# Two-layer block: gated recurrence, routed attention, causal attention and channel mixing

A Trainium2 kernel in Tile, and a series of changes to it. Each change is traced through the code, then its result is given.

The input has T = 2048 rows and D = 256 columns, so `NT` is 16 and `NQ` is 4. For each batch entry the first layer normalizes and transposes x, picks four of sixteen heads with a router, runs a gated recurrence with `DVE.tensor_tensor_scan` and computes full attention for the chosen heads; the second layer computes causal attention for four groups of four heads and then a channel mix. Attention runs in blocks of 512 queries: `maxima0` or `maxima1` finds the score maxima of one block while `in_turn` interleaves the `attend0` or `attend1` of the block before it. Scores go through PSUM pool `psc`, ACT writes `Exp` of them into SBUF tiles of tag `p`, and `weigh` multiplies those with `v` one step later. The scheduler derives waits from reads and writes of the tiles, and a slot is reused only when all readers of its tile are done.

## The inputs

The reference program's inputs, by name, type and shape:

~~~text
L0_attn_x: float32 [4, 2048, 256]
L0_attn_Wa: float32 [256, 256]
L0_attn_Wx: float32 [256, 256]
L0_attn_ba: float32 [256]
L0_attn_bx: float32 [256]
L0_attn_Lam: float32 [256]
L0_ffn_Wq: float32 [256, 1024]
L0_ffn_bq: float32 [1024]
L0_ffn_Wk: float32 [256, 1024]
L0_ffn_bk: float32 [1024]
L0_ffn_Wv: float32 [256, 1024]
L0_ffn_bv: float32 [1024]
L0_ffn_Wr: float32 [256, 16]
L0_ffn_br: float32 [16]
L0_ffn_Wo: float32 [256, 256]
L0_ffn_bo: float32 [256]
L1_attn_W_q: float32 [256, 256]
L1_attn_b_q: float32 [256]
L1_attn_W_k: float32 [256, 256]
L1_attn_b_k: float32 [256]
L1_attn_W_v: float32 [256, 256]
L1_attn_b_v: float32 [256]
L1_attn_W_o: float32 [256, 256]
L1_attn_b_o: float32 [256]
L1_ffn_W_r: float32 [256, 256]
L1_ffn_W_k: float32 [256, 256]
L1_ffn_W_v: float32 [256, 256]
L1_ffn_mu_r: float32 [256]
L1_ffn_mu_k: float32 [256]
~~~

## The kernel

This version passes the check below.

~~~python
import math
from contextlib import ExitStack
import concourse.bass as bass
import concourse.tile as tile
from concourse import mybir
from concourse.masks import make_identity
from concourse._compat import with_exitstack
FP = mybir.dt.float32
U32 = mybir.dt.uint32
AF = mybir.ActivationFunctionType
ALU = mybir.AluOpType
AX = mybir.AxisListType
P = 128
QB = 512
EPS = 1e-5
MASKED = -1e30
def in_turn(*streams):
    live = [s for s in streams if s is not None]
    while live:
        live = [s for s in live if next(s, StopIteration) is not StopIteration]
@with_exitstack
def two_layers(ctx: ExitStack, tc: tile.TileContext, x, Wa, Wx, ba, bx, Lam,
               Wq, bq, Wk, bk, Wv, bv, Wr, br, Wo, bo,
               Wq1, bq1, Wk1, bk1, Wv1, bv1, Wo1, bo1,
               W_r, W_k, W_v, mu_r, mu_k, out):
    nc = tc.nc
    PE, ACT, DVE, POOL, SP = nc.tensor, nc.scalar, nc.vector, nc.gpsimd, nc.sync
    B, T, D = x.shape
    assert D == 2 * P and T % 1024 == 0
    NT = T // P
    NQ = T // QB
    NH, NA, DH = 16, 4, 64
    NG, DH1 = 4, 16
    SC0 = 1.0 / math.sqrt(DH)
    SC1 = 1.0 / math.sqrt(DH1)
    const = ctx.enter_context(tc.tile_pool(name="const", bufs=1))
    big = ctx.enter_context(tc.tile_pool(name="big", bufs=5))
    half = ctx.enter_context(tc.tile_pool(name="half", bufs=6))
    pex = ctx.enter_context(tc.tile_pool(name="pex", bufs=4))
    c4 = ctx.enter_context(tc.tile_pool(name="c4", bufs=4))
    c2 = ctx.enter_context(tc.tile_pool(name="c2", bufs=3))
    hw = ctx.enter_context(tc.tile_pool(name="hw", bufs=2))
    sm = ctx.enter_context(tc.tile_pool(name="sm", bufs=2))
    psc = ctx.enter_context(tc.tile_pool(name="psc", bufs=3, space=bass.MemoryType.PSUM))
    pms = ctx.enter_context(tc.tile_pool(name="pms", bufs=2, space=bass.MemoryType.PSUM))
    def big_tile(name):
        return big.tile([P, 2 * T], FP, tag="big", name=name)
    def half_tile(name):
        return half.tile([P, T], FP, tag="half", name=name)
    def c4_tile(name):
        return c4.tile([P, 2, QB], FP, tag="c4", name=name)
    def c2_tile(name):
        return c2.tile([P, QB], FP, tag="c2", name=name)
    def score_tile(name):
        return psc.tile([P, 2, QB], FP, tag="sc", name=name)
    def bank(name):
        return pms.tile([P, QB], FP, tag="ms", name=name)
    def load_x(b):
        t = big_tile(f"x_{b}").rearrange("p (n d) -> p n d", d=D)
        src = x[b].rearrange("(n p) d -> p n d", p=P)
        for q in range(NQ):
            SP.dma_start(t[:, 4 * q:4 * q + 4, :], src[:, 4 * q:4 * q + 4, :])
        return t
    x_next = load_x(0)
    ident = const.tile([P, P], FP, tag="ident", name="ident")
    make_identity(nc, ident)
    mean_w = const.tile([P, P], FP, tag="mean_w", name="mean_w")
    POOL.memset(mean_w, 1.0 / T)
    cmask = const.tile([P, P], FP, tag="cmask", name="cmask")
    cmaskT = const.tile([P, P], FP, tag="cmaskT", name="cmaskT")
    for m, sign in ((cmask, 1), (cmaskT, -1)):
        POOL.memset(m, 0.0)
        POOL.affine_select(out=m, in_=m, compare_op=ALU.is_ge, fill=MASKED, base=0,
                           pattern=[[-sign, P]], channel_multiplier=sign)
    eps_c = const.tile([P, 1], FP, tag="eps", name="eps_c")
    POOL.memset(eps_c, EPS)
    one_c = const.tile([P, 1], FP, tag="one", name="one_c")
    POOL.memset(one_c, 1.0)
    def load_w(w, name, pool=None, tag=None):
        cols = w.shape[1]
        t = (pool or const).tile([P, 2, cols], FP, tag=tag or name, name=name)
        ACT.dma_start(t, w.rearrange("(c p) f -> p c f", p=P))
        return t
    def load_row(v, name):
        t = const.tile([P, v.shape[0]], FP, tag=name, name=name)
        ACT.dma_start(t, v.partition_broadcast(P))
        return t
    wa, wx = load_w(Wa, "wa"), load_w(Wx, "wx")
    rows = c4.tile([14, P], FP, tag="c4", name="rows")
    POOL.memset(rows, 0.0)
    for i, v in enumerate((ba, bx, Lam, mu_r, mu_k)):
        ACT.dma_start(rows[2 * i:2 * i + 2, :], v.rearrange("(c p) -> c p", p=P))
    ACT.dma_start(rows[10:14, :].rearrange("g (j s) -> g j s", s=32)[:, :, 0:DH1],
                  bq1.rearrange("(g j d) -> g j d", j=4, d=DH1))
    rowk = c4.tile([NG, P], FP, tag="c4", name="rowk")
    POOL.memset(rowk, 0.0)
    POOL.memset(rowk.rearrange("g (j s) -> g j s", s=32)[:, :, DH1:DH1 + 1], 1.0)
    ACT.dma_start(rowk.rearrange("g (j s) -> g j s", s=32)[:, :, 0:DH1],
                  bk1.rearrange("(g j d) -> g j d", j=4, d=DH1))
    cols = const.tile([P, 18], FP, tag="cols", name="cols")
    pv = bank("ps_cols")
    PE.transpose(pv[:, 0:14], rows, ident[:14, :14])
    PE.transpose(pv[:, 14:18], rowk, ident[:NG, :NG])
    DVE.tensor_copy(cols, pv[:, 0:18])
    ba_c, bx_c, mu_rc, mu_kc = cols[:, 0:2], cols[:, 2:4], cols[:, 6:8], cols[:, 8:10]
    bq1_c, bk1_c = cols[:, 10:14], cols[:, 14:18]
    a_c = const.tile([P, 2], FP, tag="a_c", name="a_c")
    ACT.activation(a_c, cols[:, 4:6], AF.Sigmoid)
    omm = const.tile([P, 4], FP, tag="omm", name="omm")
    DVE.tensor_scalar(omm, cols[:, 6:10], -1.0, 1.0, ALU.mult, ALU.add)
    omm_r, omm_k = omm[:, 0:2], omm[:, 2:4]
    wr, br_b = load_w(Wr, "wr"), load_row(br, "br_b")
    wo, bo_b = load_w(Wo, "wo"), load_row(bo, "bo_b")
    def padded(w, name):
        n = load_w(w, name + "_n", c4, "c4")
        t = const.tile([P, 2, NG * P], FP, tag=name, name=name)
        POOL.memset(t, 0.0)
        for c in range(2):
            POOL.tensor_copy(t[:, c, :].rearrange("p (h s) -> p h s", s=32)[:, :, 0:DH1],
                             n[:, c, :].rearrange("p (h d) -> p h d", d=DH1))
        return t
    wq1, wk1 = padded(Wq1, "wq1"), padded(Wk1, "wk1")
    wv1, bv1_b = load_w(Wv1, "wv1"), load_row(bv1, "bv1_b")
    wo1 = const.tile([P, NG, D], FP, tag="wo1", name="wo1")
    POOL.memset(wo1, 0.0)
    wo1_v = Wo1.rearrange("(g j d) e -> j d g e", j=4, d=DH1)
    for j in range(4):
        ACT.dma_start(wo1[32 * j:32 * j + DH1, :, :], wo1_v[j])
    bo1_b = load_row(bo1, "bo1_b")
    def transposed(w, name):
        n = load_w(w, name + "_n", c4, "c4")
        t = const.tile([P, 2, D], FP, tag=name, name=name)
        ps = bank("ps_" + name).rearrange("p (c d) -> p c d", c=2)
        for c in range(2):
            for d in range(2):
                PE.transpose(ps[:, c, d * P:(d + 1) * P], n[:, d, c * P:(c + 1) * P], ident)
        DVE.tensor_copy(t, ps)
        return t
    w_rT, w_kT, w_vT = transposed(W_r, "w_rT"), transposed(W_k, "w_kT"), transposed(W_v, "w_vT")
    nms = []
    for i in range(2):
        nm = const.tile([P, 4, P], FP, tag=f"nm{i}", name=f"nm{i}")
        POOL.memset(nm, 0.0)
        nms.append(nm)
    def normed_T(xt, name):
        st = sm.tile([P, NT, 6], FP, tag="st", name=f"st_{name}")
        mv = sm.tile([P, NT, 2], FP, tag="mv", name=f"mv_{name}")
        for t in range(NT):
            DVE.bn_stats(st[:, t, :], xt[:, t, :])
            DVE.bn_aggr(mv[:, t, :], st[:, t, :])
        rs = sm.tile([P, NT], FP, tag="rs", name=f"rs_{name}")
        ACT.activation(rs, mv[:, :, 1:2].rearrange("p n o -> p (n o)"), AF.Sqrt, bias=eps_c)
        DVE.reciprocal(rs, rs)
        xT = big_tile(f"xT_{name}").rearrange("p (c t) -> p c t", c=2)
        for q in range(NQ):
            xn = c4_tile(f"xn_{name}_{q}").rearrange("p a (b d) -> p (a b) d", d=D)
            for i in range(4):
                t = 4 * q + i
                DVE.tensor_scalar(xn[:, i, :], xt[:, t, :], mv[:, t, 0:1], rs[:, t:t + 1],
                                  ALU.subtract, ALU.mult)
            for c in range(2):
                ps = bank(f"ps_xT_{name}_{q}_{c}")
                for i in range(4):
                    PE.transpose(ps[:, i * P:(i + 1) * P], xn[:, i, c * P:(c + 1) * P], ident)
                (ACT.copy if c == 0 else DVE.tensor_copy)(xT[:, c, q * QB:(q + 1) * QB], ps)
        return xT
    def recurrence(b, xT):
        at, bt, y = (big_tile(f"{n}_{b}").rearrange("p (c t) -> p c t", c=2) for n in ("at", "bt", "y"))
        for w, bias, dst in ((wa, ba_c, at), (wx, bx_c, bt)):
            for h in range(2):
                for q in range(NQ):
                    ps = bank(f"ps_g_{b}")
                    for c in range(2):
                        PE.matmul(ps, lhsT=w[:, c, h * P:(h + 1) * P], rhs=xT[:, c, q * QB:(q + 1) * QB],
                                  start=(c == 0), stop=(c == 1))
                    ACT.activation(dst[:, h, q * QB:(q + 1) * QB], ps, AF.Sigmoid, bias=bias[:, h:h + 1])
        for h in range(2):
            ACT.activation(at[:, h, :], at[:, h, :], AF.Exp, scale=-math.log(8.0))
            DVE.tensor_scalar(at[:, h, :], at[:, h, :], a_c[:, h:h + 1], None, ALU.mult)
            POOL.tensor_tensor(bt[:, h, :], bt[:, h, :], xT[:, h, :], ALU.mult)
            POOL.tensor_tensor(y[:, h, :], at[:, h, :], at[:, h, :], ALU.mult)
        for h in range(2):
            ACT.activation(y[:, h, :], y[:, h, :], AF.Sqrt, bias=one_c, scale=-1.0)
            POOL.tensor_tensor(bt[:, h, :], bt[:, h, :], y[:, h, :], ALU.mult)
            DVE.tensor_tensor_scan(y[:, h, :], at[:, h, :], bt[:, h, :], 0.0, ALU.mult, ALU.add)
        return y
    def choose(b, xT):
        s = sm.tile([P, 2], FP, tag="xsum", name=f"xsum_{b}")
        DVE.tensor_reduce(s, xT, AX.X, ALU.add)
        ws = sm.tile([P, 2, NH], FP, tag="ws", name=f"ws_{b}")
        ps = bank(f"ps_r_{b}")
        for c in range(2):
            DVE.tensor_scalar(ws[:, c, :], wr[:, c, :], s[:, c:c + 1], None, ALU.mult)
        for c in range(2):
            PE.matmul(ps[:, 0:NH], lhsT=mean_w, rhs=ws[:, c, :], start=(c == 0), stop=(c == 1))
        dist = sm.tile([P, NH], FP, tag="dist", name=f"dist_{b}")
        DVE.tensor_tensor(dist, ps[:, 0:NH], br_b, ALU.add)
        m = sm.tile([P, 4], FP, tag="gm", name=f"gm_{b}")
        DVE.tensor_reduce(m[:, 0:1], dist, AX.X, ALU.max, negate=True)
        ACT.activation(dist, dist, AF.Exp, bias=m[:, 0:1])
        DVE.tensor_reduce(m[:, 1:2], dist, AX.X, ALU.add)
        DVE.reciprocal(m[:, 1:2], m[:, 1:2])
        DVE.tensor_scalar(dist, dist, m[:, 1:2], None, ALU.mult)
        top = sm.tile([P, 8], FP, tag="top", name=f"top_{b}")
        idx = sm.tile([P, 8], U32, tag="idx", name=f"idx_{b}")
        DVE.max(top, dist)
        DVE.max_index(idx, top, dist)
        g = sm.tile([P, 5], FP, tag="g", name=f"g_{b}")
        DVE.tensor_scalar(m[:, 2:3], top[:, 0:1], -1.0, None, ALU.mult)
        ACT.activation(g[:, 0:NA], top[:, 0:NA], AF.Exp, bias=m[:, 2:3])
        ACT.activation(g[:, 4:5], m[:, 2:3], AF.Exp)
        DVE.tensor_reduce(m[:, 3:4], g[:, 0:NA], AX.X, ALU.add)
        DVE.tensor_scalar(g[:, 4:5], g[:, 4:5], float(NH - NA), m[:, 3:4], ALU.mult, ALU.add)
        DVE.reciprocal(g[:, 4:5], g[:, 4:5])
        DVE.tensor_scalar(g[:, 0:NA], g[:, 0:NA], g[:, 4:5], None, ALU.mult)
        heads = []
        wq_v, wk_v, wv_v = (w.rearrange("(c p) f -> p c f", p=P) for w in (Wq, Wk, Wv))
        for k in range(NA):
            h = nc.values_load(idx[0:1, k:k + 1], engines=[mybir.EngineType.SP],
                               min_val=0, max_val=NH - 1)
            sel = bass.ds(h * DH, DH)
            wqk = hw.tile([P, 2, P], FP, tag="wqk", name=f"wqk_{b}_{k}")
            wv_ = hw.tile([P, 2, DH], FP, tag="wv", name=f"wv_{b}_{k}")
            bqk = hw.tile([P, 1], FP, tag="bqk", name=f"bqk_{b}_{k}", bufs=4)
            bv_ = hw.tile([P, DH], FP, tag="bv", name=f"bv_{b}_{k}")
            SP.dma_start(wqk[:, :, 0:DH], wq_v[:, :, sel])
            SP.dma_start(wqk[:, :, DH:P], wk_v[:, :, sel])
            SP.dma_start(wv_, wv_v[:, :, sel])
            SP.dma_start(bqk[0:DH, :], bq[sel].rearrange("(d o) -> d o", o=1))
            SP.dma_start(bqk[DH:P, :], bk[sel].rearrange("(d o) -> d o", o=1))
            SP.dma_start(bv_, bv[sel].partition_broadcast(P))
            heads.append((wqk, wv_, bqk, bv_, g[:, k:k + 1]))
        return heads
    def project0(b, k, xT, head):
        wqk, wv_, bqk, bv_, g = head
        qT, kT = half_tile(f"q0_{b}_{k}"), half_tile(f"k0_{b}_{k}")
        v = half_tile(f"v0_{b}_{k}").rearrange("p (n f) -> p n f", f=P)
        POOL.memset(kT[DH:DH + 1, :], 1.0)
        POOL.memset(v[:, :, DH:P], 1.0)
        for q in range(NQ):
            blk = slice(q * QB, (q + 1) * QB)
            ps = bank(f"ps_qk_{b}_{k}_{q}")
            for c in range(2):
                PE.matmul(ps, lhsT=wqk[:, c, :], rhs=xT[:, c, blk], start=(c == 0), stop=(c == 1))
            DVE.tensor_scalar(qT[0:DH, blk], ps[0:DH, :], bqk[0:DH, :], g[0:DH, :], ALU.add, ALU.mult)
            DVE.tensor_scalar(kT[0:DH, blk], ps[DH:P, :], bqk[DH:P, :], g[DH:P, :], ALU.add, ALU.mult)
        DVE.tensor_scalar(bv_, bv_, g, None, ALU.mult)
        for q in range(NT // 8):
            ps = bank(f"ps_v_{b}_{k}_{q}").rearrange("p (n d) -> p n d", d=DH)
            for i in range(8):
                t = 8 * q + i
                for c in range(2):
                    PE.matmul(ps[:, i, :], lhsT=xT[:, c, t * P:(t + 1) * P], rhs=wv_[:, c, :],
                              start=(c == 0), stop=(c == 1))
            DVE.scalar_tensor_tensor(v[:, 8 * q:8 * q + 8, 0:DH], ps, g,
                                     bv_.unsqueeze(1).to_broadcast([P, 8, DH]), ALU.mult, ALU.add)
        return qT, kT, v
    def maxima0(b, k, q, qT, kT):
        mx = sm.tile([P, 4, T // 1024], FP, tag="mx0", name=f"mx0_{b}_{k}_{q}")
        for t in range(4):
            qs = slice(q * QB + t * P, q * QB + (t + 1) * P)
            for kk in range(T // 1024):
                s = score_tile(f"m0_{b}_{k}_{q}")
                for i in range(2):
                    k0 = kk * 1024 + i * QB
                    PE.matmul(s[:, i, :], lhsT=qT[0:DH, qs], rhs=kT[0:DH, k0:k0 + QB], start=True, stop=True)
                DVE.tensor_reduce(mx[:, t, kk:kk + 1], s, AX.XY, ALU.max)
                yield
        nm = sm.tile([P, 4], FP, tag="nm0", name=f"nm0_{b}_{k}_{q}")
        DVE.tensor_reduce(nm, mx, AX.X, ALU.max, negate=True)
        ps = bank(f"ps_nm0_{b}_{k}_{q}")
        for t in range(4):
            PE.matmul(ps[0:1, t * P:(t + 1) * P], lhsT=nm[:, t:t + 1], rhs=ident, start=True, stop=True)
        DVE.tensor_copy(qT[DH:DH + 1, q * QB:(q + 1) * QB], ps[0:1, :])
    def attend0(b, k, q, qT, kT, v, vals):
        blk = slice(q * QB, (q + 1) * QB)
        acc = bank(f"acc0_{b}_{k}_{q}")
        def weigh(i, p):
            for j in range(2):
                t = 2 * i + j
                PE.matmul(acc, lhsT=v[:, t, :], rhs=p[:, j, :], start=(t == 0), stop=(t == NT - 1))
        before = None
        for i in range(NT // 2):
            s = score_tile(f"s0_{b}_{k}_{q}")
            for j in range(2):
                t = 2 * i + j
                PE.matmul(s[:, j, :], lhsT=kT[0:DH + 1, t * P:(t + 1) * P], rhs=qT[0:DH + 1, blk],
                          start=True, stop=True)
            p = pex.tile([P, 2, QB], FP, tag="p", name=f"p0_{b}_{k}_{q}")
            ACT.activation(p, s, AF.Exp, scale=SC0)
            if before is not None:
                weigh(*before)
            before = (i, p)
            yield
        weigh(*before)
        r0 = DH * (k % 2)
        rd = c2_tile(f"rd0_{b}_{k}_{q}")
        DVE.reciprocal(rd[r0:r0 + DH, :], acc[DH:P, :])
        DVE.tensor_tensor(vals[r0:r0 + DH, k // 2, blk], acc[0:DH, :], rd[r0:r0 + DH, :], ALU.mult)
    def project1(b, g, xT):
        qT, kT = half_tile(f"q1_{b}_{g}"), half_tile(f"k1_{b}_{g}")
        v = half_tile(f"v1_{b}_{g}").rearrange("p (n h s) -> p n h s", h=4, s=32)
        POOL.memset(v[:, :, :, DH1:32], 1.0)
        for q in range(NQ):
            blk = slice(q * QB, (q + 1) * QB)
            for w, bias, dst in ((wq1, bq1_c, qT), (wk1, bk1_c, kT)):
                ps = bank(f"ps_qk1_{b}_{g}_{q}")
                for c in range(2):
                    PE.matmul(ps, lhsT=w[:, c, g * P:(g + 1) * P], rhs=xT[:, c, blk],
                              start=(c == 0), stop=(c == 1))
                DVE.tensor_scalar(dst[:, blk], ps, bias[:, g:g + 1], None, ALU.add)
        bias = bv1_b[:, g * 64:(g + 1) * 64].rearrange("p (h d) -> p h d", d=DH1)
        for q in range(NT // 8):
            ps = bank(f"ps_v1_{b}_{g}_{q}")
            for i in range(8):
                t = 8 * q + i
                for c in range(2):
                    PE.matmul(ps[:, i * 64:(i + 1) * 64], lhsT=xT[:, c, t * P:(t + 1) * P],
                              rhs=wv1[:, c, g * 64:(g + 1) * 64], start=(c == 0), stop=(c == 1))
            DVE.tensor_tensor(v[:, 8 * q:8 * q + 8, :, 0:DH1],
                              ps.rearrange("p (n h d) -> p n h d", h=4, d=DH1),
                              bias.unsqueeze(1).to_broadcast([P, 8, 4, DH1]), ALU.add)
        return qT, kT, v
    def maxima1(b, g, q, qT, kT):
        mx = sm.tile([P, 4, 4, q + 1], FP, tag="mx1", name=f"mx1_{b}_{g}_{q}",
                     padded_shape=[P, 4, 4, NQ])
        for t in range(4):
            qs = slice(q * QB + t * P, q * QB + (t + 1) * P)
            for kc in range(q + 1):
                n = (t + 1) * P if kc == q else QB
                ss = [score_tile(f"m1_{b}_{g}_{q}_{i}") for i in range(2)]
                for j in range(4):
                    r = slice(32 * j, 32 * j + 32)
                    PE.matmul(ss[j // 2][:, j % 2, 0:n], lhsT=qT[r, qs], rhs=kT[r, kc * QB:kc * QB + n],
                              start=True, stop=True)
                for i, s in enumerate(ss):
                    if kc == q:
                        DVE.tensor_tensor(s[:, :, n - P:n], s[:, :, n - P:n],
                                          cmask.unsqueeze(1).to_broadcast([P, 2, P]), ALU.add)
                    DVE.tensor_reduce(mx[:, t, 2 * i:2 * i + 2, kc:kc + 1], s[:, :, 0:n], AX.X, ALU.max)
                yield
        nm = nms[q % 2]
        DVE.tensor_reduce(nm.rearrange("p t (h s) -> p t h s", s=32)[:, :, :, DH1:DH1 + 1], mx,
                          AX.X, ALU.max, negate=True)
        ps = bank(f"ps_nm1_{b}_{g}_{q}")
        for t in range(4):
            PE.transpose(ps[:, t * P:(t + 1) * P], nm[:, t, :], ident)
        blk = slice(q * QB, (q + 1) * QB)
        DVE.tensor_tensor(qT[:, blk], ps, qT[:, blk], ALU.add)
    def attend1(b, g, q, qT, kT, v, vals):
        acc = bank(f"acc1_{b}_{g}_{q}")
        last = 4 * q + 3
        def weigh(t, c0, ps):
            for j in range(4):
                PE.matmul(acc[32 * j:32 * j + 32, c0:QB], lhsT=v[:, t, j, :], rhs=ps[j // 2][:, j % 2, c0:QB],
                          start=(t == 0), stop=(t == last))
        before = None
        for t in range(last + 1):
            c0 = max(t - 4 * q, 0) * P
            ss = [score_tile(f"s1_{b}_{g}_{q}_{i}") for i in range(2)]
            for j in range(4):
                r = slice(32 * j, 32 * j + 32)
                PE.matmul(ss[j // 2][:, j % 2, c0:QB], lhsT=kT[r, t * P:(t + 1) * P],
                          rhs=qT[r, q * QB + c0:(q + 1) * QB], start=True, stop=True)
            ps = []
            for i in range(2):
                if t >= 4 * q:
                    DVE.tensor_tensor(ss[i][:, :, c0:c0 + P], ss[i][:, :, c0:c0 + P],
                                      cmaskT.unsqueeze(1).to_broadcast([P, 2, P]), ALU.add)
                p = pex.tile([P, 2, QB], FP, tag="p", name=f"p1_{b}_{g}_{q}")
                ACT.activation(p[:, :, c0:QB], ss[i][:, :, c0:QB], AF.Exp, scale=SC1)
                ps.append(p)
            if before is not None:
                weigh(*before)
            before = (t, c0, ps)
            yield
        weigh(*before)
        rd = c2_tile(f"rd1_{b}_{g}_{q}")
        DVE.stream_shuffle(rd, acc, [DH1] * 32)
        DVE.reciprocal(rd, rd)
        DVE.tensor_tensor(vals[g][:, q * QB:(q + 1) * QB], acc, rd, ALU.mult)
    def channel_mix(b, q, xT, x1, vals):
        mixed = []
        for n, mu, om in (("xr", mu_rc, omm_r), ("xk", mu_kc, omm_k)):
            m = c4_tile(f"{n}_{b}_{q}")
            lo = 1 if q == 0 else 0
            for c in range(2):
                if lo:
                    POOL.memset(m[:, c, 0:1], 0.0)
                DVE.tensor_scalar(m[:, c, lo:QB], xT[:, c, q * QB - 1 + lo:(q + 1) * QB - 1],
                                  om[:, c:c + 1], None, ALU.mult)
                DVE.scalar_tensor_tensor(m[:, c, :], xT[:, c, q * QB:(q + 1) * QB], mu[:, c:c + 1],
                                         m[:, c, :], ALU.mult, ALU.add)
            mixed.append(m)
        xr, xk = mixed
        ka = c4_tile(f"ka_{b}_{q}")
        for d in range(2):
            ps = bank(f"ps_k_{b}_{q}")
            for c in range(2):
                PE.matmul(ps, lhsT=w_kT[:, c, d * P:(d + 1) * P], rhs=xk[:, c, :], start=(c == 0), stop=(c == 1))
            ACT.activation(ka[:, d, :], ps, AF.Relu)
            POOL.tensor_tensor(ka[:, d, :], ka[:, d, :], ka[:, d, :], ALU.mult)
        for u in range(2):
            ar = score_tile(f"ar_{b}_{q}_{u}")
            kv = bank(f"ps_kv_{b}_{q}_{u}")
            for i in range(2):
                t = 2 * u + i
                ts_ = slice(t * P, (t + 1) * P)
                o = slice(i * D, (i + 1) * D)
                for c in range(2):
                    PE.matmul(ar[:, 1, o], lhsT=xr[:, c, ts_], rhs=w_rT[:, c, :], start=(c == 0), stop=(c == 1))
                for g in range(NG):
                    PE.matmul(ar[:, 0, o], lhsT=vals[g][:, q * QB + t * P:q * QB + (t + 1) * P],
                              rhs=wo1[:, g, :], start=(g == 0), stop=(g == NG - 1))
                for c in range(2):
                    PE.matmul(kv[:, o], lhsT=ka[:, c, ts_], rhs=w_vT[:, c, :], start=(c == 0), stop=(c == 1))
            sg = c2_tile(f"sg_{b}_{q}_{u}")
            ACT.activation(sg, ar[:, 1, :], AF.Sigmoid)
            DVE.tensor_tensor(sg, kv, sg, ALU.mult)
            n0 = 4 * q + 2 * u
            xs = x1[:, n0:n0 + 2, :].rearrange("p n d -> p (n d)")
            DVE.tensor_tensor(xs, ar[:, 0, :], xs, ALU.add)
            POOL.tensor_tensor(xs, xs, sg, ALU.add)
            SP.dma_start(out[b].rearrange("(n p) d -> p n d", p=P)[:, n0:n0 + 2, :], x1[:, n0:n0 + 2, :])
    for b in range(B):
        xt = x_next
        xT = normed_T(xt, f"0_{b}")
        heads = choose(b, xT)
        y = recurrence(b, xT)
        for n in range(NT):
            POOL.tensor_tensor(xt[:, n, :], xt[:, n, :], bo_b, ALU.add)
        vals = big_tile(f"vals0_{b}").rearrange("p (c t) -> p c t", c=2)
        before = None
        for k in range(NA):
            qkv = project0(b, k, xT, heads[k])
            for q in range(NQ):
                in_turn(maxima0(b, k, q, *qkv[:2]), before)
                before = attend0(b, k, q, *qkv, vals)
        in_turn(before)
        for n in range(NT):
            ps = bank(f"ps_x1_{b}_{n}")
            ts_ = slice(n * P, (n + 1) * P)
            for c in range(2):
                PE.matmul(ps[:, 0:D], lhsT=vals[:, c, ts_], rhs=wo[:, c, :], start=(c == 0), stop=False)
            for c in range(2):
                PE.matmul(ps[:, c * P:(c + 1) * P], lhsT=y[:, c, ts_], rhs=ident, start=False, stop=(c == 1))
            DVE.tensor_tensor(xt[:, n, :], ps[:, 0:D], xt[:, n, :], ALU.add)
        x1 = xt
        xT = normed_T(x1, f"1_{b}")
        if b + 1 < B:
            x_next = load_x(b + 1)
        for n in range(NT):
            POOL.tensor_tensor(x1[:, n, :], x1[:, n, :], bo1_b, ALU.add)
        vv = [big_tile(f"vals1_{b}_{i}").rearrange("p (g t) -> p g t", g=2) for i in range(2)]
        vals1 = [vv[g // 2][:, g % 2, :] for g in range(NG)]
        before = None
        for g in range(NG):
            qkv = project1(b, g, xT)
            for q in range(NQ):
                in_turn(maxima1(b, g, q, *qkv[:2]), before)
                before = attend1(b, g, q, *qkv, vals1)
        in_turn(before)
        for q in range(NQ):
            channel_mix(b, q, xT, x1, vals1)
_INS = ['L0_attn_x', 'L0_attn_Wa', 'L0_attn_Wx', 'L0_attn_ba', 'L0_attn_bx', 'L0_attn_Lam',
        'L0_ffn_Wq', 'L0_ffn_bq', 'L0_ffn_Wk', 'L0_ffn_bk', 'L0_ffn_Wv', 'L0_ffn_bv',
        'L0_ffn_Wr', 'L0_ffn_br', 'L0_ffn_Wo', 'L0_ffn_bo',
        'L1_attn_W_q', 'L1_attn_b_q', 'L1_attn_W_k', 'L1_attn_b_k', 'L1_attn_W_v', 'L1_attn_b_v',
        'L1_attn_W_o', 'L1_attn_b_o',
        'L1_ffn_W_r', 'L1_ffn_W_k', 'L1_ffn_W_v', 'L1_ffn_mu_r', 'L1_ffn_mu_k']
def kernel(**inputs):
    import numpy as _np
    import concourse.bacc as _bacc
    import concourse.tile as _tile
    from concourse import mybir as _mybir
    from concourse.bass_utils import run_bass_kernel_spmd as _run
    nc = _bacc.Bacc("TRN2", target_bir_lowering=False, num_devices=1)
    arrays, args = {}, []
    for name in _INS:
        a = _np.ascontiguousarray(inputs[name])
        arrays[f"in_{name}_dram"] = a
        args.append(nc.dram_tensor(f"in_{name}_dram", a.shape, _mybir.dt.from_np(a.dtype), kind="ExternalInput").ap())
    shape = inputs['L0_attn_x'].shape
    args.append(nc.dram_tensor("out_0_dram", shape, _mybir.dt.float32, kind="ExternalOutput").ap())
    with _tile.TileContext(nc) as tc:
        two_layers(tc, *args)
    r = _run(nc, [arrays], core_ids=[0])
    return r.results[0]["out_0_dram"]
~~~

## The check

Each version is built for the chip and then run in the instruction-level simulator with its race detector on. The run must end, and the outputs must be finite and agree with the reference within bounds. A version can fail by a data race (a PSUM bank conflict among them), a semaphore race, a deadlock, NaN or inf, wrong values, a read of memory that it has not written, or a refusal by the build. The simulator fills memory that was never written with NaN and refuses most reads of bytes that still belong to an earlier tile. Tile gives a tile its slot at its first write; tiles of one tag take their slots in the order in which the code first writes them, while other ready work may be reordered; a deadlock over slots is found when the kernel is built.

## Change 1, to the kernel above

~~~diff
--- before.py
+++ after.py
@@ -38,7 +38,7 @@
     half = ctx.enter_context(tc.tile_pool(name="half", bufs=6))
     pex = ctx.enter_context(tc.tile_pool(name="pex", bufs=4))
     c4 = ctx.enter_context(tc.tile_pool(name="c4", bufs=4))
-    c2 = ctx.enter_context(tc.tile_pool(name="c2", bufs=3))
+    c2 = ctx.enter_context(tc.tile_pool(name="c2", bufs=4))
     hw = ctx.enter_context(tc.tile_pool(name="hw", bufs=2))
     sm = ctx.enter_context(tc.tile_pool(name="sm", bufs=2))
     psc = ctx.enter_context(tc.tile_pool(name="psc", bufs=3, space=bass.MemoryType.PSUM))
@@ -378,7 +378,7 @@
         rd = c2_tile(f"rd1_{b}_{g}_{q}")
         DVE.stream_shuffle(rd, acc, [DH1] * 32)
         DVE.reciprocal(rd, rd)
-        DVE.tensor_tensor(vals[g][:, q * QB:(q + 1) * QB], acc, rd, ALU.mult)
+        DVE.tensor_tensor(vals[:, g, q * QB:(q + 1) * QB], acc, rd, ALU.mult)
     def channel_mix(b, q, xT, x1, vals):
         mixed = []
         for n, mu, om in (("xr", mu_rc, omm_r), ("xk", mu_kc, omm_k)):
@@ -410,7 +410,7 @@
                 for c in range(2):
                     PE.matmul(ar[:, 1, o], lhsT=xr[:, c, ts_], rhs=w_rT[:, c, :], start=(c == 0), stop=(c == 1))
                 for g in range(NG):
-                    PE.matmul(ar[:, 0, o], lhsT=vals[g][:, q * QB + t * P:q * QB + (t + 1) * P],
+                    PE.matmul(ar[:, 0, o], lhsT=vals[:, g, q * QB + t * P:q * QB + (t + 1) * P],
                               rhs=wo1[:, g, :], start=(g == 0), stop=(g == NG - 1))
                 for c in range(2):
                     PE.matmul(kv[:, o], lhsT=ka[:, c, ts_], rhs=w_vT[:, c, :], start=(c == 0), stop=(c == 1))
@@ -452,7 +452,11 @@
         for n in range(NT):
             POOL.tensor_tensor(x1[:, n, :], x1[:, n, :], bo1_b, ALU.add)
         vv = [big_tile(f"vals1_{b}_{i}").rearrange("p (g t) -> p g t", g=2) for i in range(2)]
-        vals1 = [vv[g // 2][:, g % 2, :] for g in range(NG)]
+        class Vals:
+            def __getitem__(self, key):
+                p, g, t = key
+                return vv[g // 2][p, g % 2, t]
+        vals1 = Vals()
         before = None
         for g in range(NG):
             qkv = project1(b, g, xT)
~~~

The change gives pool `c2` four buffers instead of three and replaces the list `vals1` with a `Vals` object that `attend1` and `channel_mix` index with three subscripts. Two things are to be checked: whether all SBUF pools together fit in a partition with the larger `c2`, and whether each `vals[:, g, ...]` access reaches the same part of `vv` as the list entry `vals[g]` did.

A `c2` tile of `[P, QB]` floats is 2,048 bytes per partition, so four slots take 8,192. `const` holds 36,256: nine tiles of 2,048, three of 4,096, three of 1,024, four of 512 and 416 of small ones. `big` takes 5 × 16,384, `half` 6 × 8,192, `pex` and `c4` 4 × 4,096 each, and `hw` 3,712. These pools come to 212,000 bytes.

The Trainium skill, page "SBUF — State Buffer", gives 224 KiB per partition less 16 KiB of DMA scratch, which is 212,992. `sm` is the last SBUF pool opened. Its thirteen tags, rounded up to 32 bytes, sum to 1,248 (`st` 384, `mx1` 256, `mv` and `ws` 128 each, `rs` and `dist` 64 each, seven of 32), and `bufs=2` makes 2,496. No more than 992 bytes remain, so `sm` cannot be placed.

For `vals[:, g, ...]`, `__getitem__` returns `vv[g // 2][p, g % 2, t]`, the columns the list entry held. That place is right; the pools are not.

Verdict: the build refuses it.

Result: the version was refused by the build.

~~~text
ValueError: Not enough space for pool "sm" with 2.4375 kb per partition, max_allocated=0 in MemoryType.SB. There was 0.8125 kb per partition left
  Pool allocated at kernel.py:43
  line 490, in kernel: two_layers(tc, *args)
~~~

## Change 2, to the kernel above

~~~diff
--- before.py
+++ after.py
@@ -36,9 +36,9 @@
     const = ctx.enter_context(tc.tile_pool(name="const", bufs=1))
     big = ctx.enter_context(tc.tile_pool(name="big", bufs=5))
     half = ctx.enter_context(tc.tile_pool(name="half", bufs=6))
-    pex = ctx.enter_context(tc.tile_pool(name="pex", bufs=4))
+    pex = ctx.enter_context(tc.tile_pool(name="pex", bufs=3))
     c4 = ctx.enter_context(tc.tile_pool(name="c4", bufs=4))
-    c2 = ctx.enter_context(tc.tile_pool(name="c2", bufs=3))
+    c2 = ctx.enter_context(tc.tile_pool(name="c2", bufs=4))
     hw = ctx.enter_context(tc.tile_pool(name="hw", bufs=2))
     sm = ctx.enter_context(tc.tile_pool(name="sm", bufs=2))
     psc = ctx.enter_context(tc.tile_pool(name="psc", bufs=3, space=bass.MemoryType.PSUM))
~~~

The change lowers pool `pex` from four buffers to three and raises pool `c2` from three to four. Two things are to be checked: whether `attend1` can always obtain slots for its two new `p` tiles while `before` still holds two that `weigh` has yet to read, and whether all SBUF pools together fit in a partition with the new sizes.

`attend1` writes two `p` tiles per step and holds the previous two in `before`: four tiles against three slots. At step t the first `ACT.activation` takes the third slot and the second finds none free. A slot returns through `weigh(*before)`, whose matmuls for j = 0 and 1 are the only readers of the first held tile. They need the `Exp` of step t − 1, `v` and `acc`, and nothing that step t writes into `p`. On PE they follow the score matmuls of step t, which come ahead of both `Exp` calls and whose `psc` slots return through the `Exp` of step t − 1 and the reductions of `maxima1`. So PE reaches them while ACT waits, the slot comes free and the second `Exp` runs; no circle closes. `attend0` holds one tile and writes one, two of three.

`pex` takes 3 × 4,096 and `c2` 4 × 2,048 bytes per partition. With `const` 36,256, `big` 81,920, `half` 49,152, `c4` 16,384, `hw` 3,712 and `sm` 2 × 1,248, the sum is 210,400. The SBUF page of the Trainium skill leaves 212,992 beside the DMA scratch, so every pool fits.

Verdict: it passes the check.

Result: the version passed the check.

## Change 3, to the kernel above

~~~diff
--- before.py
+++ after.py
@@ -364,11 +364,11 @@
                           rhs=qT[r, q * QB + c0:(q + 1) * QB], start=True, stop=True)
             ps = []
             for i in range(2):
+                p = pex.tile([P, 2, QB], FP, tag="p", name=f"p1_{b}_{g}_{q}", bufs=4)
+                ACT.activation(p[:, :, c0:QB], ss[i][:, :, c0:QB], AF.Exp, scale=SC1)
                 if t >= 4 * q:
-                    DVE.tensor_tensor(ss[i][:, :, c0:c0 + P], ss[i][:, :, c0:c0 + P],
-                                      cmaskT.unsqueeze(1).to_broadcast([P, 2, P]), ALU.add)
-                p = pex.tile([P, 2, QB], FP, tag="p", name=f"p1_{b}_{g}_{q}")
-                ACT.activation(p[:, :, c0:QB], ss[i][:, :, c0:QB], AF.Exp, scale=SC1)
+                    POOL.affine_select(out=p[:, :, c0:c0 + P], in_=p[:, :, c0:c0 + P], compare_op=ALU.is_ge,
+                                       fill=0.0, base=0, pattern=[[0, 2], [1, P]], channel_multiplier=-1)
                 ps.append(p)
             if before is not None:
                 weigh(*before)
@@ -378,7 +378,7 @@
         rd = c2_tile(f"rd1_{b}_{g}_{q}")
         DVE.stream_shuffle(rd, acc, [DH1] * 32)
         DVE.reciprocal(rd, rd)
-        DVE.tensor_tensor(vals[g][:, q * QB:(q + 1) * QB], acc, rd, ALU.mult)
+        DVE.tensor_tensor(vals[:, g, q * QB:(q + 1) * QB], acc, rd, ALU.mult)
     def channel_mix(b, q, xT, x1, vals):
         mixed = []
         for n, mu, om in (("xr", mu_rc, omm_r), ("xk", mu_kc, omm_k)):
@@ -410,7 +410,7 @@
                 for c in range(2):
                     PE.matmul(ar[:, 1, o], lhsT=xr[:, c, ts_], rhs=w_rT[:, c, :], start=(c == 0), stop=(c == 1))
                 for g in range(NG):
-                    PE.matmul(ar[:, 0, o], lhsT=vals[g][:, q * QB + t * P:q * QB + (t + 1) * P],
+                    PE.matmul(ar[:, 0, o], lhsT=vals[:, g, q * QB + t * P:q * QB + (t + 1) * P],
                               rhs=wo1[:, g, :], start=(g == 0), stop=(g == NG - 1))
                 for c in range(2):
                     PE.matmul(kv[:, o], lhsT=ka[:, c, ts_], rhs=w_vT[:, c, :], start=(c == 0), stop=(c == 1))
@@ -452,7 +452,11 @@
         for n in range(NT):
             POOL.tensor_tensor(x1[:, n, :], x1[:, n, :], bo1_b, ALU.add)
         vv = [big_tile(f"vals1_{b}_{i}").rearrange("p (g t) -> p g t", g=2) for i in range(2)]
-        vals1 = [vv[g // 2][:, g % 2, :] for g in range(NG)]
+        class Vals:
+            def __getitem__(self, key):
+                p, g, t = key
+                return vv[g // 2][p, g % 2, t]
+        vals1 = Vals()
         before = None
         for g in range(NG):
             qkv = project1(b, g, xT)
~~~

The change makes `attend1` apply `Exp` first and mask `p` afterwards with `POOL.affine_select`, and it indexes `vals1` through a `Vals` object. Two things are to be checked: whether the select keeps exactly the entries `cmaskT` left unmasked and puts zero elsewhere whatever `Exp` produced, and whether `Vals` gives `attend1` and `channel_mix` the same part of `vv` for each `g`.

`kT` is `lhsT` in the score matmul, so a partition of `ss[i]` is a key and a column a query. `pattern=[[0, 2], [1, P]]` with `channel_multiplier=-1` tests column − partition ≥ 0 for both heads in `p`. `cmaskT` was built with sign −1, hence `[[1, P]]` and multiplier −1: the same test. Failing entries receive `fill=0.0` instead of the input, not a product with it. `p` lies in SBUF, which POOL reaches; the select waits for ACT's write, and `weigh` waits for the select. `bufs=4` equals the four slots of `pex`.

`attend1` writes `vals[:, g, ...]`, which becomes `vv[g // 2][p, g % 2, t]`: tile 0 for g = 0 and 1, tile 1 for g = 2 and 3. `channel_mix` reads through the same expression. `__getitem__` looks up `vv` when called, and `in_turn(before)` and the `channel_mix` loop end before the next `b` rebinds it, so writes and reads meet in the same columns.

Verdict: it passes the check.

Result: the version passed the check.

## Change 4, on top of change 3

~~~diff
--- before.py
+++ after.py
@@ -364,11 +364,11 @@
                           rhs=qT[r, q * QB + c0:(q + 1) * QB], start=True, stop=True)
             ps = []
             for i in range(2):
-                p = pex.tile([P, 2, QB], FP, tag="p", name=f"p1_{b}_{g}_{q}", bufs=4)
+                if t >= 4 * q:
+                    DVE.tensor_tensor(ss[i][:, :, c0:c0 + P], ss[i][:, :, c0:c0 + P],
+                                      cmaskT.unsqueeze(1).to_broadcast([P, 2, P]), ALU.add)
+                p = pex.tile([P, 2, QB], FP, tag="p", name=f"p1_{b}_{g}_{q}")
                 ACT.activation(p[:, :, c0:QB], ss[i][:, :, c0:QB], AF.Exp, scale=SC1)
-                if t >= 4 * q:
-                    POOL.affine_select(out=p[:, :, c0:c0 + P], in_=p[:, :, c0:c0 + P], compare_op=ALU.is_ge,
-                                       fill=0.0, base=0, pattern=[[0, 2], [1, P]], channel_multiplier=-1)
                 ps.append(p)
             if before is not None:
                 weigh(*before)
~~~

The change makes `attend1` add `cmaskT` to the diagonal block of `ss[i]` before `Exp`, in place of the `POOL.affine_select` on `p` after it. Two things are to be checked: whether every masked score in `ss[i]` is in place before `ACT.activation` reads it, and whether the `Vals` object still in use addresses the same columns of `vv` when written and when read.

The score matmuls write `ss[j // 2][:, j % 2, c0:QB]`, each head in its own 2 KiB bank. For t ≥ 4q, `DVE.tensor_tensor` adds `cmaskT` in place to the 128 columns from c0 of both heads. `ACT.activation` reads columns c0 to 511 of the same tile, overlapping both writers, so it waits for PE and DVE. The Trainium skill, page "PSUM — Partial Sum Buffer", allows VectorE one tensor input from PSUM and 4-byte writes; here only `ss[i]` is in PSUM, and it is fp32. A masked entry near −1e30, scaled by 0.25, gives `Exp` zero. Columns from c0 + 128 on hold queries later than every key of the tile and need no mask.

`attend1` writes `vals[:, g, q * QB:(q + 1) * QB]`, which `__getitem__` maps to `vv[g // 2][p, g % 2, t]`. `channel_mix` reads 128-column pieces of that range for the same `g` through the same mapping. Both finish inside one pass over `b`, before `vv` is rebound, so each read finds what was written.

Verdict: it passes the check.

Result: the version passed the check.

## Change 5, on top of change 2

~~~diff
--- before.py
+++ after.py
@@ -36,7 +36,7 @@
     const = ctx.enter_context(tc.tile_pool(name="const", bufs=1))
     big = ctx.enter_context(tc.tile_pool(name="big", bufs=5))
     half = ctx.enter_context(tc.tile_pool(name="half", bufs=6))
-    pex = ctx.enter_context(tc.tile_pool(name="pex", bufs=3))
+    pex = ctx.enter_context(tc.tile_pool(name="pex", bufs=4))
     c4 = ctx.enter_context(tc.tile_pool(name="c4", bufs=4))
     c2 = ctx.enter_context(tc.tile_pool(name="c2", bufs=4))
     hw = ctx.enter_context(tc.tile_pool(name="hw", bufs=2))
~~~

The change raises pool `pex` from three buffers to four and leaves `c2` at four. Two things are to be checked: whether all SBUF pools together fit in a partition with `pex` and `c2` both at four, and whether the slots of tag `p` cover the tiles that `attend1` holds in `before` together with the two it writes next.

A `p` tile of `[P, 2, QB]` floats is 4,096 bytes per partition, so `pex` with four slots takes 16,384; `c2` with four takes 8,192. `const` adds 36,256, `big` 5 × 16,384 = 81,920, `half` 6 × 8,192 = 49,152, `c4` 16,384 and `hw` 3,712 (`wqk` 2,048, `wv` 1,024, `bv` 512, `bqk` 128). That is 212,000 bytes ahead of `sm`, the last SBUF pool opened.

A partition has 224 KiB less 16 KiB of DMA scratch, 212,992 bytes, which leaves no more than 992. `sm` needs two slots for each of thirteen tags: `st` 384, `mx1` 256, `mv` 128, `ws` 128, `rs` 64, `dist` 64 and seven of 32, together 1,248, doubled to 2,496. It does not fit behind the others.

In `attend1`, `before` holds two `p` tiles and the step writes two more, exactly the four slots, so both `Exp` calls find room ahead of `weigh`. The slots of tag `p` suffice, but the pools as a whole overflow the partition at `sm`.

Verdict: the build refuses it.

Result: the version was refused by the build.

~~~text
ValueError: Not enough space for pool "sm" with 2.4375 kb per partition, max_allocated=0 in MemoryType.SB. There was 0.8125 kb per partition left
  Pool allocated at kernel.py:43
  line 486, in kernel: two_layers(tc, *args)
~~~

## Change 6, to the kernel above

~~~diff
--- before.py
+++ after.py
@@ -364,11 +364,11 @@
                           rhs=qT[r, q * QB + c0:(q + 1) * QB], start=True, stop=True)
             ps = []
             for i in range(2):
+                p = pex.tile([P, 2, QB], FP, tag="p", name=f"p1_{b}_{g}_{q}", bufs=4)
+                ACT.activation(p[:, :, c0:QB], ss[i][:, :, c0:QB], AF.Exp, scale=SC1)
                 if t >= 4 * q:
-                    DVE.tensor_tensor(ss[i][:, :, c0:c0 + P], ss[i][:, :, c0:c0 + P],
-                                      cmaskT.unsqueeze(1).to_broadcast([P, 2, P]), ALU.add)
-                p = pex.tile([P, 2, QB], FP, tag="p", name=f"p1_{b}_{g}_{q}")
-                ACT.activation(p[:, :, c0:QB], ss[i][:, :, c0:QB], AF.Exp, scale=SC1)
+                    POOL.affine_select(out=p[:, :, c0:c0 + P], in_=p[:, :, c0:c0 + P], compare_op=ALU.is_ge,
+                                       fill=0.0, base=0, pattern=[[0, 2], [1, P]], channel_multiplier=-1)
                 ps.append(p)
             if before is not None:
                 weigh(*before)
~~~

The change makes `attend1` apply `Exp` to unmasked scores and then zero the diagonal block's masked entries in `p` with `POOL.affine_select`. Two things are to be checked: whether the select's `pattern` and `channel_multiplier` keep the same key and query pairs as `cmaskT`, and whether `Exp` results for scores left out of `maxima1` never reach `weigh`, however large they are.

`cmaskT` is built in the loop with sign −1, so its `affine_select` has `pattern=[[1, P]]` and `channel_multiplier=-1`: zero where column ≥ partition, `MASKED` elsewhere. The new select tests the same difference, and `[0, 2]` repeats it for both heads of `p`. `kT` is `lhsT`, so partitions are keys and columns queries, and c0 lines up the query tile with key tile t. The pairs kept are those with key ≤ query.

`maxima1` takes blocks below q whole and, in block q, the first `(t + 1) * P` keys with `cmask` on the last 128; it leaves out the pairs with key > query. Their `Exp` may be large. Inside columns c0 to c0 + 127 of `p` the select replaces them by `fill=0.0`; it does not multiply. Columns below c0 are never computed, and `weigh` reads only `c0:QB`. POOL's write to `p` depends on ACT's, and the matmul on POOL's, so `weigh` meets only zeros there. `bufs=4` agrees with the four slots of `pex`.

Verdict: it passes the check.

Result: the version passed the check.

## Change 7, on top of change 4

~~~diff
--- before.py
+++ after.py
@@ -36,9 +36,9 @@
     const = ctx.enter_context(tc.tile_pool(name="const", bufs=1))
     big = ctx.enter_context(tc.tile_pool(name="big", bufs=5))
     half = ctx.enter_context(tc.tile_pool(name="half", bufs=6))
-    pex = ctx.enter_context(tc.tile_pool(name="pex", bufs=4))
+    pex = ctx.enter_context(tc.tile_pool(name="pex", bufs=3))
     c4 = ctx.enter_context(tc.tile_pool(name="c4", bufs=4))
-    c2 = ctx.enter_context(tc.tile_pool(name="c2", bufs=3))
+    c2 = ctx.enter_context(tc.tile_pool(name="c2", bufs=4))
     hw = ctx.enter_context(tc.tile_pool(name="hw", bufs=2))
     sm = ctx.enter_context(tc.tile_pool(name="sm", bufs=2))
     psc = ctx.enter_context(tc.tile_pool(name="psc", bufs=3, space=bass.MemoryType.PSUM))
~~~

The change sets pool `pex` to three buffers instead of four and pool `c2` to four instead of three. Two things are to be checked: whether all SBUF pools together fit in a partition with these sizes, and whether `weigh` can free the `p` tiles held in `before` without waiting on the two `p` tiles that `attend1` writes ahead of it.

`pex` now takes 3 × 4,096 = 12,288 bytes per partition and `c2` 4 × 2,048 = 8,192. `const` has 36,256, `big` 81,920, `half` 49,152, `c4` 16,384 and `hw` 3,712, which makes 207,904 ahead of `sm`. The thirteen tags of `sm` come to 1,248 bytes, twice that with `bufs=2`, and the total is 210,400. A partition offers about 212,800 beside the DMA scratch, so all pools fit.

In step t of `attend1`, `before` holds two tiles of tag `p`; the first `Exp` fills the third slot and the second waits for a release. The matmuls of `weigh` read the held tiles and `v` and write `acc`. Their `Exp` inputs were written in step t − 1, and no operand is a `p` tile of step t. Ahead of them on PE stand the score matmuls of step t, which fill `ss` and read only `kT` and `qT`; their `psc` slots return through the `Exp` of step t − 1 and the reductions of `maxima1`. After j = 0 and 1 the first held tile has no reader left, its slot goes to the waiting `Exp`, and the step proceeds.

Verdict: it passes the check.

Result: the version passed the check.
